# A change to a kernel

A Trainium2 kernel in raw Bass for eight cores. Each change is traced through the code before it is run; then its result is given, and at the end why.

## The inputs

From the reference program:

~~~python
kernel_name = 'mk_conv_preact_d2_conv_nchw256_r2_b7f186'
~~~

The reference program's inputs, by name, type and shape, before any split over the cores:

~~~text
x: float32 [16, 128, 56, 56]
L0_conv_ke_w: float32 [128, 16, 3, 3]
L0_conv_ke_g: float32 [128]
L0_conv_ke_b: float32 [128]
L0_conv_em1_w: float32 [64, 128, 1, 1]
L0_conv_em1_g: float32 [64]
L0_conv_em1_b: float32 [64]
L0_conv_em2_w: float32 [144, 32, 1, 1]
L0_conv_em2_bias: float32 [144]
L0_conv_gn_g: float32 [144]
L0_conv_gn_b: float32 [144]
L0_conv_c1_w: float32 [128, 64, 1, 1]
L0_conv_c1_g: float32 [128]
L0_conv_c1_b: float32 [128]
L0_conv_bn_g: float32 [128]
L0_conv_bn_b: float32 [128]
L0_conv_se1_w: float32 [64, 128, 1, 1]
L0_conv_se1_bias: float32 [64]
L0_conv_se_g: float32 [64]
L0_conv_se_b: float32 [64]
L0_conv_se2_w: float32 [256, 64, 1, 1]
L0_conv_se2_bias: float32 [256]
L1_conv_offset_w: float32 [18, 128, 3, 3]
L1_conv_offset_b: float32 [18]
L1_conv_deform_w: float32 [128, 128, 3, 3]
L1_conv_gn_gamma: float32 [128]
L1_conv_gn_beta: float32 [128]
~~~

## The kernel

This version passes the check below. Parts that the changes do not touch are left out, as marked.

~~~python
from contextlib import ExitStack
from itertools import groupby
import numpy as np
import concourse.bass as bass
from concourse import mybir
from concourse.alu_op_type import AluOpType as ALU
ACT = mybir.ActivationFunctionType
F32 = mybir.dt.float32
F32R = mybir.dt.float32r
BF16 = mybir.dt.bfloat16
I32 = mybir.dt.int32
C = 128
CORES = 8
IMAGES = 2
HW = 56
PIX = HW * HW
PADW = HW + 2
TAPS = 9
ROWS = 8
CHUNKS = HW // ROWS
CPX = ROWS * HW
EPS = 1e-5
BN_SCALE = float(np.float32(1.0) / np.sqrt(np.float32(1.0 + EPS)))
HID = 64
SP = 8
# ... lines 26 to 29 left out
TILES = (HW - WIN) // TSTEP + 1
EDGE = WIN - REACH - 1
SRC = WIN * WIN
START = [0] + [EDGE + TSTEP * i for i in range(TILES - 2)] + [HW - EDGE]
SIZE = [EDGE] + [TSTEP] * (TILES - 2) + [EDGE]
ORDER = list(range(TILES - 2)) + [TILES - 1, TILES - 2]
AXES = 2
OFFCH = AXES * TAPS
REP = 32
CROWS = 5
OFFK = 3 * REP + CROWS
OFF_ROUNDS = ((0, 1, 2, 3), (4, 5, 6))
QUARTER = 32
QUARTERS = C // QUARTER
COLS = 3
STAGED = COLS * QUARTER
# ... lines 46 to 49 left out
SLOW_SRC = SLOW_ROWS * HW
# ... lines 51 to 82 left out
        rows = range(START[ORDER[s]], START[ORDER[s]] + SIZE[ORDER[s]])
# ... lines 84 to 107 left out
def hats_at(g, t):
# ... lines 109 to 111 left out
    first = [q] if q % (TILES * TAPS) == 0 else []
    return first + ([q + 1] if (q + 1) % (TILES * TAPS) else [])
# ... lines 114 to 124 stand in the diff
    out = []
    if c < CHUNKS:
        out += [("ke", n, c, row) for row in range(COLS)] + [("k", n, c), ("c1", n, c), ("v", n, c)]
# ... lines 128 to 136 left out
def work_order():
    ke = lambda n, c: [("ke", n, c, row) for row in range(COLS)] + [("k", n, c)]
    c1 = lambda n, c: [("c1", n, c), ("v", n, c)]
    em1 = lambda n, c: [("em1", n, c), ("h", n, c)]
    em2 = lambda n, c: [("em2", n, c), ("w_stats", n, c)]
    tap = lambda n, c, *ps: [("tap", n, c, p) for p in ps]
    out = [("x_stats", 0), ("x_mean", 0), ("x_scale", 0), ("x_norm", 0), ("x_stats", 1), ("x_mean", 1), ("x_scale", 1),
           ("keep_clock", 10)]
    for c in range(CHUNKS + 2):
        turn = part_b_pieces(0, c)
        if c == 0:
            turn += [*em1(0, 0), ("keep_clock", 8)]
        elif c == 1:
# ... lines 150 to 158 stand in the diff
        rest += ke(1, s)[:1] if conv else []
        rest += [("w_stats", 1, s - 3)] if s >= 3 else []
        rest += ke(1, s)[1:2] if conv else []
# ... lines 162 to 169 left out
    for u in range(CHUNKS * TAPS):
# ... lines 171 to 174 left out
        while rest and spent * (CHUNKS - 1) * TAPS <= u * total:
            spent += cost.get(rest[0][0], 0)
# ... lines 177 to 187 stand in the diff
        early += [("y_relu", 1, c - 1)] if c else []
    steps = len(OFF_ROUNDS) * TAPS
    for u in range(steps):
# ... lines 191 to 200 stand in the diff
    def at(s, t, *stages):
        beside.setdefault((s, t), []).extend(stages)
# ... lines 203 to 244 left out
ORDER_OF_WORK = work_order()
ORDER_PLACE = {stage: i for i, stage in enumerate(ORDER_OF_WORK)}
SMALLS = ("x_mean", "w_mean", "rows", "hidden", "logits", "x1_mean", "d_mean", "far")
SMALL = {stage: i for i, stage in enumerate(stage for stage in ORDER_OF_WORK if stage[0] in SMALLS)}
ROOTS = ("x_scale", "w_scale", "x1_scale", "d_scale")
ROOT = {stage: i for i, stage in enumerate(stage for stage in ORDER_OF_WORK if stage[0] in ROOTS)}
def bank_uses():
    places, latest, taken, held = {}, {}, {}, set()
    beside_deform = [0]
    def take(use, *banks):
        before = []
        for b in banks:
            if latest.get(b) is not None and latest[b] not in before:
                before.append(latest[b])
            latest[b] = use
            taken[b] = len(places)
        places[use] = banks, before
# ... lines 262 to 264 left out
    def ring(use):
# ... lines 266 to 268 left out
        take(use, b)
        return b
# ... lines 271 to 277 stand in the diff
            take(("c1", *at), 2 if at[0] == 0 else 4)
        elif stage == "em1":
# ... lines 280 to 308 left out
BANKS = bank_uses()
class Steps:
    def __init__(self, sem, per):
        self.sem, self.per = sem, per
    def value(self, image, k):
        return image * self.per + k
def build(nc, dram):
    x_d, out_d = dram["x"], dram["out"]
    ctx = ExitStack()
    with ctx:
        def sb(name, shape, dt=F32, scope=ctx):
            return scope.enter_context(nc.sbuf_tensor(name, shape, dt))
        def sem(name, per=0):
            s = ctx.enter_context(nc.semaphore(name))
            return Steps(s, per)
        ident = sb("ident", [C, C])
        pair_avg = sb("pair_avg", [C, C])
        gsel = sb("gsel_sb", [C, C])
        ones = sb("ones_sb", [C, C])
# ... lines 328 to 334 left out
        inv_hi = sb("inv_hi", [C, TAPS, C], F32R)
        inv_lo = sb("inv_lo", [C, TAPS, C], F32R)
# ... lines 337 to 341 left out
        gn3 = sb("gn3", [C, 3, TAPS])
# ... lines 343 to 350 left out
        y_im = sb("y_im", [C, PIX])
# ... lines 352 to 357 left out
        st = sb("st", [C, CHUNKS, 6])
# ... lines 359 to 370 left out
        gw = sb("gw", [C, 3, TAPS])
        sums = sb("sums", [C, 2, IMAGES, CHUNKS])
        gap = sb("gap", [C, 4])
        att = sb("att", [C, 8])
# ... lines 375 to 385 left out
        S = sb("S", [C, s_edge + s_mid])
# ... lines 387 to 390 left out
        x_of = x_0, x_1
        xp_of = xp_0, xp
        vp_of = vp_0, vp
        h_of = h_0, h_im
        k_of = d_im, k_im
        y_of = xp_0[:].rearrange("p h w -> p (h w)")[:, 0:PIX], y_im
# ... lines 397 to 402 left out
        parts_of = (parts_view(d_im[:, 0:3 * CPX]), parts_view(y_im[:, PIX // 2:PIX // 2 + 3 * CPX]))
        rests_of = tuple(ap.rearrange("p (r q) -> p r q", r=rounds)
# ... lines 405 to 411 stand in the diff
        slow_g = S[0:SLOW_SRC, 0:SLOW_CHUNKS * C].rearrange("p (u c) -> p u c", c=C)
        slow_S = gT[0:SLOW_SRC].rearrange("p j c -> p (j c)")[:, 0:2 * CPX].rearrange("p (a q) -> p a q", a=2)
        pair = [ctx.enter_context(nc.psum_tensor(f"pair{i}", [C, 2, 512], F32)) for i in range(4)]
        bank = [pair[i // 2][:, i % 2, :] for i in range(8)]
        small = bank[7]
# ... lines 417 to 419 left out
        x_in = [[sem(f"x_in_{n}_{i}") for i in range(2)] for n in range(IMAGES)]
        coords_in = sem("coords_in")
        out_stored = sem("out_stored")
        pool_set = sem("pool_set")
        vecs_set = sem("vecs_set")
# ... lines 425 to 434 stand in the diff
        x_moments_ready = sem("x_moments_ready")
        x1_moments_ready = sem("x1_moments_ready")
# ... lines 437 to 452 left out
        h_read = sem("h_read", CHUNKS)
        h_ready = sem("h_ready", CHUNKS)
# ... lines 455 to 472 stand in the diff
        off_rest = sem("off_rest", rounds)
        off_mid = sem("off_mid", rounds)
        off_ready = sem("off_ready", rounds)
# ... lines 476 to 511 left out
            return im[:, t // 3 + c * ROWS:t // 3 + c * ROWS + ROWS, t % 3:t % 3 + HW]
        def chunk(im, c, n=C):
# ... lines 514 to 524 stand in the diff
            assert SIZE[b] == TSTEP or at == 0
            return S[0:SRC, at:at + TAPS * SIZE[b] * HW].rearrange("p (t r w) -> p t r w", t=TAPS, w=HW)
# ... lines 527 to 533 left out
        def part_of(i, p):
            rows = SIZE[band_of(i)]
# ... lines 536 to 551 left out
        def of(n, i):
            first = n % IMAGES * 4 + i
# ... lines 554 to 559 left out
        assert STAGED <= C and NORM_ROWS * NORM_PIECES == HW
        def slow_small(m):
# ... lines 562 to 574 stand in the diff
            def load_x(n):
                for i, (lo, hi) in enumerate(((0, HALF * CPX), (HALF * CPX, PIX))):
                    sp.dma_start(x_of[n][:, lo:hi], x_d[n][:, lo:hi]).then_inc(x_in[n][i].sem, 16)
# ... lines 578 to 633 left out
        def _(pool):
# ... lines 635 to 640 left out
            def root(n, i, kind):
                pool.wait_ge(gn_var.sem, i + 1)
                pool.tensor_tensor(rstd[:, of(n, kind)], var[:, of(n, kind)], half_neg[:], ALU.pow
                                   ).then_inc(gn_rstd.sem, 1)
# ... lines 645 to 658 stand in the diff
                if s == 0 and k == 0:
                    pool.wait_ge(xp1_ready.sem, xp1_ready.value(d + 1, 0))
# ... lines 661 to 664 left out
                for j in range(len(group(k))):
                    last = pool.tensor_copy(
                        win[:, w % 2, j * SRC:(j + 1) * SRC].rearrange("p (r w) -> p r w", w=WIN),
                        xp1_of[d][:, y:y + WIN, x + TSTEP * j:x + TSTEP * j + WIN])
                last.then_inc(win_copied.sem, 1)
            def clear_offsets(n):
# ... lines 671 to 691 stand in the diff
                    offsets_split(pool, pool, *at, parts_of[at[0]], rests_of[at[0]])
                elif stage_name == "r_clear":
# ... lines 694 to 718 left out
        def _(act):
            act.wait_ge(pool_set.sem, N_POOL)
            nc.scalar.activation(idle[:, 0:1], half_neg[:], ACT.Relu)
            def normalise_x(n):
                act.wait_ge(xp_scale.sem, n + 1)
                for rows in (slice(0, FIRST_ROWS[n]), slice(FIRST_ROWS[n], HW)):
                    nc.scalar.activation(inner(xp_of[n])[:, rows, :], rows3(x_of[n][:])[:, rows, :], ACT.Identity,
                                         scale=rstd[:, of(n, GN_X)], bias=shift[:, of(n, 0)]
# ... lines 727 to 732 stand in the diff
                                     ).then_inc(xp1_ready.sem, 1)
            def k_relu(n, c):
# ... lines 735 to 738 left out
                nc.scalar.activation(chunk(k_of[n], c), bank[BANKS["ke", n, c][0][0]][:, 0:CPX], ACT.Relu, scale=bns[:, 0:1],
                                     bias=vec("ke_b"), accum_out=sums[:, 0, n, c:c + 1]).then_inc(k_ready.sem, 1)
            def v_scale(n, c):
# ... lines 742 to 747 stand in the diff
                z = bank[BANKS["em1", n, c][0][0]][:, 0:CPX]
                nc.scalar.activation(chunk(h_of[n], c), z, ACT.Relu, scale=bns[:, 2:3], bias=vec("em1_b"))
                if u >= 2:
                    act.wait_ge(h_ready.sem, u - 1)
# ... lines 752 to 760 stand in the diff
                nc.scalar.activation(chunk(y_of[n], i), chunk(y_of[n], i), ACT.Copy, scale=att[:, 0:1]).then_inc(y_scaled.sem, 1)
            def offsets_first(n, i, place, parts):
                rows = len(OFF_ROUNDS[i]) * REP
# ... lines 764 to 769 stand in the diff
                n = SIZE[b] * SIZE[j]
                act.wait_ge(slot_mm.sem, SLOT["sample", i, k] + 1)
                src = bank[BANKS["sample", i, k][0][0]][:, 0:nt * n].rearrange("p (t q) -> p t q", t=nt)
                at = SIZE[b] * START[j]
                nc.scalar.activation(samples_of(i)[:, t0:t0 + nt, at:at + n], src, ACT.Copy,
                                     scale=1.0 if i < ACT_CUTS else -1.0).then_inc(slot_read.sem, 1)
            def read_conv(i, p):
                b = band_of(i)
                _, n, rows = part_of(i, p)
                got = bank[BANKS["conv", i, p][0][0]][:, 0:n]
                to = rows3(d_of[i // TILES])[:, START[b]:START[b] + rows, :]
# ... lines 781 to 814 left out
            def exponentials(n):
                act.wait_ge(logit_ready.sem, n + 1)
                nc.scalar.activation(att[:, 4:6], att[:, 2:4], ACT.Exp).then_inc(exp_ready.sem, 1)
# ... lines 818 to 821 left out
            for stage_name, *at in ORDER_OF_WORK:
# ... lines 823 to 825 left out
                    k_relu(*at)
                elif stage_name == "v":
# ... lines 828 to 837 stand in the diff
                    normalise_x1(at[0], x_of[at[0]], xp1_of[at[0]])
                elif stage_name == "off_split":
# ... lines 840 to 874 left out
        def _(dve):
# ... lines 876 to 885 left out
            def chain(steps, image, first=0):
                count = [first]
                def link(ins):
                    count[0] += 1
                    ins.then_inc(steps.sem, 1)
                    dve.wait_ge(steps.sem, steps.value(image, count[0]))
                return link
# ... lines 893 to 921 left out
            def h_low(n, c):
                u = n * CHUNKS + c
                dve.wait_ge(h_read.sem, u + 1)
                rest = chunk(h_of[n], c)[HID:C]
                nc.vector.tensor_tensor(rest, h_full[:, u % 2, :], rest, ALU.subtract).then_inc(h_ready.sem, 1)
            def w_stats(n, c):
# ... lines 928 to 930 left out
                nc.vector.bn_stats(st2[:, c, :], bank[second][last_tap, 0:CPX]).then_inc(em2_read.sem, 1)
            def w_moments(n):
# ... lines 933 to 940 left out
                nc.vector.tensor_tensor(mvw2[:, 2:3], mvw2[:, 0:1], mvw2[:, 0:1], ALU.mult).then_inc(w_moments_ready.sem, 1)
            def w_var(n):
                group_var(chain(w_chain, n, 2), n, SMALL["w_mean", n], ROOT["w_scale", n], GN_W)
            def w_scale(n):
                link = chain(w_chain, n, 4)
                j = ROOT["w_scale", n]
                gs, _ = norm_small(j)
                dve.wait_ge(gn_rstd.sem, j + 1)
# ... lines 949 to 973 stand in the diff
                    dve.wait_ge(v_ready.sem, v_ready.value(n, CHUNKS))
# ... lines 975 to 997 stand in the diff
                nc.vector.tensor_reduce(gap[:, 0:1], sums[:, 0, n, :], AX, ALU.add)
                link(nc.vector.tensor_reduce(gap[:, 1:2], sums[:, 1, n, :], AX, ALU.add))
                nc.vector.tensor_scalar(gap[:, 2:3], gap[:, 0:1], gap[:, 1:2], 1.0 / PIX, ALU.add, ALU.mult
                                        ).then_inc(gap_ready.sem, 1)
            def attention_hidden(n):
                i = SMALL["hidden", n]
                dve.wait_ge(small_mm.sem, i + 1)
                nc.vector.tensor_scalar(se_t[:, 0:1], small[0:HID, 0:1], vec("se1_bias", HID), bns[0:HID, 4:5],
                                        ALU.add, ALU.mult).then_inc(small_read.sem, 1)
                dve.wait_ge(small_read.sem, i + 1)
                nc.vector.tensor_scalar(se_t[:, 1:2], se_t[:, 0:1], vec("se_b", HID), 0.0, ALU.add, ALU.max
                                        ).then_inc(t_ready.sem, 1)
            def attention_logits(n):
# ... lines 1011 to 1014 left out
                nc.vector.tensor_tensor(att[:, 0:2], small[:, 0:2], vecs[:, b0:b0 + 2], ALU.add).then_inc(small_read.sem, 1)
                dve.wait_ge(small_read.sem, i + 1)
# ... lines 1017 to 1019 left out
            def attention_weights(n):
                link = chain(att_chain, n, 2)
# ... lines 1022 to 1024 left out
                link(nc.vector.tensor_scalar(att[:, 0:2], att[:, 4:6], att[:, 7:8], None, ALU.mult))
            def x1_sum(n, i):
# ... lines 1027 to 1041 stand in the diff
                gs, _ = norm_small(j)
                group_var(chain(x1_chain, n, 2), n, i, j, GN_X1)
                dve.wait_ge(gn_rstd.sem, j + 1)
                nc.vector.tensor_scalar(shift[:, of(n, 1)], gs[:, 0:1], rstd[:, of(n, GN_X1)], -1.0, ALU.mult, ALU.mult
# ... lines 1046 to 1051 stand in the diff
            def offsets_rest(n, i, place, parts, rests):
                rows = len(OFF_ROUNDS[i]) * REP
                dve.wait_ge(off_hi.sem, off_hi.value(n, i + 1))
                nc.vector.scalar_tensor_tensor(rests[0:rows, i, :], place[0:rows, 0:CPX], vec("offset_b", rows), parts[0:rows, 0, i, :],
                                               ALU.add, ALU.subtract).then_inc(off_rest.sem, 1)
            def offsets_reach(n, i, parts):
                rows = len(OFF_ROUNDS[i]) * REP
# ... lines 1059 to 1061 left out
            def far_most():
# ... lines 1063 to 1067 left out
            def far_flag():
                i = SMALL["far",]
                dve.wait_ge(small_mm.sem, i + 1)
                nc.vector.tensor_copy(flag_f[:], small[0:1, 0:1]).then_inc(small_read.sem, 1)
# ... lines 1072 to 1116 left out
            def d_norm(n, i, j):
                link = chain(d_chain, n, 1)
# ... lines 1119 to 1123 left out
                nc.vector.tensor_tensor(shift[:, of(n, 3)], vec("gn_beta"), tmp, ALU.subtract).then_inc(d_scale.sem, 1)
            def final_sum(n, i):
# ... lines 1126 to 1140 stand in the diff
                    normalise_x1(at[0], x_of[at[0]], xp1_of[at[0]])
                elif stage_name == "x1_scale":
                    x1_scale(*at, SMALL["x1_mean", at[0]], ROOT[here])
# ... lines 1144 to 1150 stand in the diff
                    d_norm(*at, SMALL["d_mean", at[0]], ROOT[here])
                elif stage_name == "finish" and at[0] == IMAGES - 1:
                    final_sum(*at)
            dve.wait_ge(flag_set.sem, 1)
            with dve.If(dve.value_load(flag_i[0:1, 0:1], min_val=0, max_val=C) > 0):
                for m in range(IMAGES):
# ... lines 1157 to 1169 left out
                    for c in range(CHUNKS):
# ... lines 1171 to 1184 left out
                        nc.vector.bn_stats(std[:, c, :], bank[5][:, 0:CPX]).then_inc(slow_stats.sem, 1)
# ... lines 1186 to 1189 left out
        def _(pe):
            mm = nc.tensor.matmul
            def bank_free(*use):
                for kind, *at in BANKS[use][1]:
                    if kind in SMALLS:
                        pe.wait_ge(small_read.sem, SMALL[(kind, *at)] + 1)
                    elif kind == "ke":
                        pe.wait_ge(k_ready.sem, k_ready.value(at[0], at[1] + 1))
                    elif kind == "c1":
                        pe.wait_ge(v_ready.sem, v_ready.value(at[0], at[1] + 1))
                    elif kind == "em1":
                        pe.wait_ge(h_read.sem, h_read.value(at[0], at[1] + 1))
                    elif kind == "em2":
# ... lines 1203 to 1208 stand in the diff
                        pe.wait_ge(p_ready.sem, at[0] + 1)
                    elif kind == "sources":
                        pe.wait_ge(win_read.sem, at[0] + 1)
                    else:
                        pe.wait_ge(slot_read.sem, SLOT[(kind, *at)] + 1)
            def keep_clock(times):
                for _ in range(times):
                    mm(bank[0][:, 0:C], pair_avg[:], pair_avg[:], start=True, stop=True)
            def group_mean(kind, ready, image):
                pe.wait_ge(ready.sem, image + 1)
                mm(small[:, 0:3], pair_avg[:], mv[:, kind, :], start=True, stop=True).then_inc(small_mm.sem, 1)
            def kernel_mean(n):
                pe.wait_ge(w_moments_ready.sem, n + 1)
                mm(small[:, 0:3], gsel[:], mvw[:], start=True, stop=False)
# ... lines 1223 to 1229 stand in the diff
                    bank_free("ke", n, c)
                g = next(i for i, cs in enumerate(KE_GROUPS[n]) if c in cs)
# ... lines 1232 to 1234 left out
                place = bank[BANKS["ke", n, c][0][0]]
                for i in range(QUARTERS):
                    seen = stage[KE_BUFFER[n][g]][:, i, :].rearrange("p (h w) -> p h w", w=PADW)[:, top:top + ROWS, 0:HW]
                    last = mm(place[i * QUARTER:(i + 1) * QUARTER, 0:CPX], ke_w[:, i, row, :], seen,
                              start=row == 0, stop=row == COLS - 1)
                if row == COLS - 1:
                    last.then_inc(ke_mm.sem, 1)
            def c1(n, c):
                bank_free("c1", n, c)
                pe.wait_ge(xp_ready.sem, xp_ready.value(n + 1, 0))
                mm(bank[BANKS["c1", n, c][0][0]][:, 0:CPX], c1_w[:], shifted(xp_of[n], 4, c), start=True, stop=True
                   ).then_inc(c1_mm.sem, 1)
            def em1(n, c):
                bank_free("em1", n, c)
                pe.wait_ge(k_ready.sem, k_ready.value(n, c + 1))
                o = bank[BANKS["em1", n, c][0][0]][:, 0:CPX]
                mm(o, em1_w[:, 0, :], shifted(xp_of[n], 4, c), start=True, stop=False)
                mm(o, em1_w[:, 1, :], chunk(k_of[n], c), start=False, stop=True).then_inc(em1_mm.sem, 1)
            def em2(n, c):
                bank_free("em2", n, c)
                pe.wait_ge(h_ready.sem, h_ready.value(n, c + 1))
                first, second = BANKS["em2", n, c][0]
                for o, cols in ((bank[first][:, 0:CPX], slice(0, C)), (bank[second][last_tap, 0:CPX], slice(C, None))):
                    mm(o, em2_hi[:, cols], chunk(h_of[n], c), start=True, stop=False)
                    last = mm(o, em2_lo[:, cols], chunk(h_of[n], c), start=False, stop=True)
                last.then_inc(em2_mm.sem, 1)
# ... lines 1261 to 1268 stand in the diff
                mm(place, inv_lo[:, TAP_ORDER[p], :], chunk(h_of[n], c), start=False, stop=True).then_inc(we_mm.sem, 1)
            def attention_hidden(n):
                pe.wait_ge(gap_ready.sem, n + 1)
                mm(small[0:HID, 0:1], se1_w[:], gap[:, 2:3], start=True, stop=True).then_inc(small_mm.sem, 1)
            def attention_logits(n):
# ... lines 1274 to 1279 stand in the diff
                for j, c in enumerate(OFF_ROUNDS[i]):
                    last = mm(place[j * REP:(j + 1) * REP, 0:CPX], off_w[:, t, :], shifted(x, t, c),
                              start=t == 0, stop=t == TAPS - 1)
                if t == TAPS - 1:
                    last.then_inc(off_mm.sem, 1)
# ... lines 1285 to 1315 left out
            def step(g, t):
# ... lines 1317 to 1336 left out
                    convolution(*share)
                if g < BANDS and t in WIN_AT:
# ... lines 1339 to 1345 stand in the diff
            for stage_name, *at in ORDER_OF_WORK:
                if (stage_name, *at) == ("off", 0, 0, 0):
# ... lines 1348 to 1414 left out
        first = g * per % QUARTER
# ... lines 1416 to 1418 left out
    em1 = np.zeros((C, 2, HID), f)
# ... lines 1420 to 1496 left out
~~~

## The check

Each version is built for the chip and then run in the instruction-level simulator with its race detector on. The run must end, and the outputs must be finite and agree with the reference within bounds. A version can fail by a data race, a semaphore race, a deadlock, NaN or inf, wrong values, a read of memory that it has not written, or a refusal by the build. The simulator fills memory that was never written with NaN and refuses most reads of bytes that still belong to an earlier tile. The race detector takes semaphore waits and drains, with what follows from them, as order. Queue order serves between TensorE's matmuls and transposes, except in the row-tile case below; on another engine it does not order a compute instruction's write after an earlier compute instruction's read, whatever the distance. It also counts as data races, when nothing orders them, two engines on one PSUM bank and 32-partition quadrant, reads included; two matmuls from different row tiles of one tiling mode into one bank and quadrant; and two Pool instructions in which different Q7 cores both read or both write the same 16 partitions, the cores being counted from each operand's start partition. A wait on an engine's compute instruction covers its earlier compute instructions. Most reads of SBUF or PSUM bytes last written under another tensor's name are refused, padding included.

## Change 1, to the kernel above

~~~diff
--- before.py
+++ after.py
@@ -114,11 +114,23 @@
 RING, CONV_WORK = ring_uses()
 SLOT = {use: i for i, use in enumerate(use for step in RING for at in step for use in at)}
 TAP_ORDER = (0, 5, 6, 7, 8, 1, 2, 3, 4)
-PAIR_FIRST, PAIR_SECOND = (1, 3), (2, 4)
-PAIR_ADDED = (3, 5)
-ADDS = TAPS - 1 - len(PAIR_FIRST)
-EARLY = 3
+PAIRS, LAST_PAIRS = ((1, 2, 3), (3, 4, 5)), ((1, 2, 3), (3, 4, 5), (5, 6, 7), (7, 8, 8))
+ADDS = TAPS - 1 - len(PAIRS)
+IMAGE_ADDS = (CHUNKS - 1) * ADDS + TAPS - 1 - len(LAST_PAIRS)
+IMAGE_PAIRS = (CHUNKS - 1) * len(PAIRS) + len(LAST_PAIRS)
+def pairs_of(c):
+    return LAST_PAIRS if c == CHUNKS - 1 else PAIRS
+def second_of(c, p):
+    return next((j for j, pair in enumerate(pairs_of(c)) if pair[1] == p), None)
+def added_at(c):
+    pairs = {first: at for first, _, at in pairs_of(c)}
+    return [(p, pairs.get(p, p)) for p in range(1, TAPS) if second_of(c, p) is None]
+def sums_to(c):
+    return min((c + 1) * ADDS, IMAGE_ADDS)
+EARLY = 4
 BESIDE_OFF = 3
+ROW_BANKS = ((7, 3, 6), (7, 6, 7))
+BY_PE = (1, 3, 5)
 FINISH = CHUNKS
 ACT_CUTS = CHUNKS - EARLY
 def part_b_pieces(n, c):
@@ -150,9 +162,9 @@
             turn = [stage for stage in turn if stage[0] not in ("em1", "h")] + [("x_norm", 1)]
         out += turn
     k = ke(1, 0) + ke(1, 1)
-    out += [("w_moments", 0), *k[0:4], ("w_mean", 0), ("w_var", 0), ("w_scale", 0), ("diag", 0, 0), *c1(1, 0), *k[4:6]]
-    out += [("rows", 0, 0), ("diag", 0, 1), ("weights", 0, 0), *k[6:8], ("rows", 0, 1), ("diag", 0, 2), ("weights", 0, 1)]
-    out += [*c1(1, 1), ("rows", 0, 2), ("weights", 0, 2), *em1(1, 0), ("h_low", 1, 0)]
+    out += [("w_moments", 0), *k[0:4], ("w_mean", 0), ("w_var", 0), ("w_scale", 0), *[("diag", 0, p) for p in range(3)]]
+    out += [*c1(1, 0), *k[4:6], *[("rows", 0, p) for p in range(3)], ("weights", 0, 0), ("weights", 0, 1), ("w_low", 0, 0)]
+    out += [("weights", 0, 2), ("w_low", 0, 1), ("w_low", 0, 2), *k[6:8], *c1(1, 1), *em1(1, 0), ("h_low", 1, 0)]
     rest = []
     for s in range(2, CHUNKS + 2):
         conv, mixed = s < CHUNKS, s <= CHUNKS
@@ -177,11 +189,14 @@
             out += [rest.pop(0)]
     out += [*rest, ("w_stats", 1, CHUNKS - 1)]
     out += [("w_moments", 1), ("w_mean", 1), ("y_relu", 0, CHUNKS - 1), ("gap", 0), ("w_var", 1), ("hidden", 0), ("w_scale", 1)]
-    out += [("logits", 0), ("exp", 0), ("att", 0), ("keep_clock", 30)]
-    out += [("x1_sum", 0, i) for i in range(CHUNKS + 2)]
-    out += [("x1_moments", 0), ("x1_mean", 0), ("keep_clock", 18), ("x1_scale", 0)]
+    out += [("logits", 0), ("exp", 0), ("att", 0), ("keep_clock", 8), ("x1_diag", 0)]
+    out += [("x1_mm", 0, c) for c in BY_PE]
+    for c in range(0, CHUNKS, 2):
+        out += [("x1_dve", 0, c)]
+        out += [("x1_dve", 0, c - 1)] if c else []
+    out += [("x1_moments", 0), ("x1_mean", 0), ("keep_clock", 14), ("x1_scale", 0)]
     out += [("x1_norm", 0, i) for i in range(NORM_PIECES)]
-    out += [("r_clear", 0), ("diag", 1, 0), ("diag", 1, 1), ("diag", 1, 2)]
+    out += [("r_clear", 0), *[("diag", 1, p) for p in range(3)]]
     early = []
     for c in range(EARLY):
         early += tap(1, c, *range(TAPS))
@@ -191,10 +206,11 @@
         i, t = divmod(u, TAPS)
         out += [("off", 0, i, t)]
         if u < BESIDE_OFF:
-            out += [("rows", 1, u), ("weights", 1, u)]
-        else:
-            beside_off = steps - BESIDE_OFF
-            out += early[(u - BESIDE_OFF) * len(early) // beside_off:(u + 1 - BESIDE_OFF) * len(early) // beside_off]
+            out += [("rows", 1, u), ("weights", 1, u), ("w_low", 1, u)]
+        elif u % 2:
+            beside_off = (steps - BESIDE_OFF + 1) // 2
+            v = (u - BESIDE_OFF) // 2
+            out += early[v * len(early) // beside_off:(v + 1) * len(early) // beside_off]
         if t == TAPS - 1:
             out += [("off_split", 0, i)]
     beside = {}
@@ -271,7 +287,9 @@
     step = None
     for stage, *at in ORDER_OF_WORK:
         if stage in SMALLS:
-            take((stage, *at), 7)
+            take((stage, *at), ROW_BANKS[at[0]][at[1]] if stage == "rows" else 7)
+        elif stage == "x1_mm":
+            take((stage, *at), BY_PE.index(at[1]))
         elif stage == "ke" and at[2] == 0:
             take(("ke", *at[:2]), at[1] % 2 if at[0] == 0 else 0)
         elif stage == "c1":
@@ -405,7 +423,7 @@
                          for ap in (d_im[:, 3 * CPX:(3 + rounds) * CPX], k_im[:, 0:rounds * CPX]))
         h_full = y_im[HID:C, 0:2 * CPX].rearrange("p (t q) -> p t q", t=2)
         diag = y_im[:, 2 * CPX:2 * CPX + TAPS * C].rearrange("p (t c) -> p t c", t=TAPS)
-        w_full = y_im[:, 2 * CPX + TAPS * C:2 * CPX + (TAPS + 3) * C].rearrange("p (t c) -> p t c", t=3)
+        w_full = y_im[:, 2 * CPX + TAPS * C:2 * CPX + (TAPS + 6) * C].rearrange("p (b t c) -> p b t c", b=2, t=3)
         slow_x = sampled[:, s_edge:s_edge + CPX]
         slow_y = sampled[:, s_edge + CPX:s_edge + 3 * CPX].rearrange("p (a q) -> p a q", a=2)
         slow_samp = sampled[:, 0:s_edge].rearrange("p (t q) -> p t q", t=TAPS)
@@ -425,10 +443,10 @@
         small_mm = sem("small_mm")
         small_read = sem("small_read")
         x_chain = sem("x_chain", 4)
-        w_chain = sem("w_chain", 7)
+        w_chain = sem("w_chain", 6)
         x1_chain = sem("x1_chain", 4)
-        y_scaled = sem("y_scaled", CHUNKS)
-        x1_part = sem("x1_part", CHUNKS)
+        y_scaled = sem("y_scaled")
+        x1_part = sem("x1_part")
         d_chain = sem("d_chain", 5)
         att_chain = sem("att_chain", 5)
         far_chain = sem("far_chain")
@@ -455,18 +473,23 @@
         em2_mm = sem("em2_mm", CHUNKS)
         em2_read = sem("em2_read", CHUNKS)
         diag_ready = sem("diag_ready", 3)
+        gw_ready = sem("gw_ready")
         w_first = sem("w_first", 3)
         w_ready = sem("w_ready", 3)
         we_mm = sem("we_mm", CHUNKS * TAPS)
         prod_ready = sem("prod_ready", CHUNKS * TAPS)
-        pair_ready = sem("pair_ready", CHUNKS * len(PAIR_ADDED))
-        added = sem("added", CHUNKS * ADDS)
+        pair_ready = sem("pair_ready", IMAGE_PAIRS)
+        added = sem("added", IMAGE_ADDS)
         y_ready = sem("y_ready", CHUNKS)
         gap_ready = sem("gap_ready", 1)
         t_ready = sem("t_ready", 1)
         logit_ready = sem("logit_ready", 1)
         exp_ready = sem("exp_ready", 1)
-        x1_ready = sem("x1_ready", CHUNKS)
+        x1_ready = sem("x1_ready")
+        x1_half = sem("x1_half")
+        x1_mm = sem("x1_mm")
+        x1_kept = sem("x1_kept")
+        att_diag = sem("att_diag")
         r_cleared = sem("r_cleared", 1)
         off_mm = sem("off_mm", rounds)
         off_hi = sem("off_hi", rounds)
@@ -514,11 +537,11 @@
             return im[0:n, c * CPX:(c + 1) * CPX]
         def rows3(ap):
             return ap.rearrange("p (r w) -> p r w", w=HW)
-        PROD_SLOTS = CHUNKS - len(PAIR_ADDED)
+        PROD_SLOTS = CHUNKS - len(PAIRS)
         def prod(n, i):
             return shifted(prod_of[n], 4, i)
-        def add_of(p):
-            return PAIR_FIRST.index(p) if p in PAIR_FIRST else p - 3
+        def add_of(c, p):
+            return [product for product, _ in added_at(c)].index(p)
         def s_of(g):
             b = band_of(g)
             at = 0 if g % 2 == 0 else s_edge
@@ -562,13 +585,16 @@
             return len(SMALL) + 2 * m
         def slow_root(m):
             return len(ROOT) + 2 * m
+        def offsets_third(engine, ops, n, i, parts, rests):
+            rows = len(OFF_ROUNDS[i]) * REP
+            second, third, rest = parts[0:rows, 1, i, :], parts[0:rows, 2, i, :], rests[0:rows, i, :]
+            engine.wait_ge(off_mid.sem, off_mid.value(n, i + 1))
+            ops.tensor_tensor(third, rest, second, ALU.subtract).then_inc(off_ready.sem, 1)
         def offsets_split(engine, ops, n, i, parts, rests):
             rows = len(OFF_ROUNDS[i]) * REP
-            second, third, rest = parts[0:rows, 1, i, :], parts[0:rows, 2, i, :], rests[0:rows, i, :]
             engine.wait_ge(off_rest.sem, off_rest.value(n, i + 1))
-            ops.tensor_copy(second, rest).then_inc(off_mid.sem, 1)
-            engine.wait_ge(off_mid.sem, off_mid.value(n, i + 1))
-            ops.tensor_tensor(third, rest, second, ALU.subtract).then_inc(off_ready.sem, 1)
+            ops.tensor_copy(parts[0:rows, 1, i, :], rests[0:rows, i, :]).then_inc(off_mid.sem, 1)
+            offsets_third(engine, ops, n, i, parts, rests)
         block = ctx.enter_context(nc.Block())
         @block.sync
         def _(sp):
@@ -645,14 +671,22 @@
             def take_wait(i):
                 pool.tensor_tensor(idle[:, i % 4:i % 4 + 1], half_neg[:], half_neg[:], ALU.mult)
             def add(n, c, j):
-                if j < len(PAIR_ADDED):
-                    pool.wait_ge(pair_ready.sem, pair_ready.value(n, c * len(PAIR_ADDED) + j + 1))
+                if j < len(pairs_of(c)):
+                    pool.wait_ge(pair_ready.sem, pair_ready.value(n, c * len(PAIRS) + j + 1))
                 else:
-                    pool.wait_ge(prod_ready.sem, prod_ready.value(n, c * TAPS + j + 4))
+                    pool.wait_ge(prod_ready.sem, prod_ready.value(n, c * TAPS + added_at(c)[j][0] + 1))
                 if j:
                     pool.wait_ge(added.sem, added.value(n, c * ADDS + j))
                 y = rows3(chunk(y_of[n], c))
                 pool.tensor_tensor(y, y, prod(n, (c * ADDS + j) % PROD_SLOTS), ALU.add).then_inc(added.sem, 1)
+            def h_low(n, c, sums):
+                u = n * CHUNKS + c
+                pool.wait_ge(h_read.sem, u + 1)
+                if sums:
+                    pool.wait_ge(added.sem, sums)
+                rest = chunk(h_of[n], c)[HID:C]
+                pool.tensor_tensor(rest, h_full[:, u % 2, :], rest, ALU.subtract).then_inc(h_ready.sem, 1)
+                pool.wait_ge(h_ready.sem, u + 1)
             def windows(g, k):
                 w = WIN_GROUPS * g + k
                 d, s = divmod(g, TILES)
@@ -671,21 +705,24 @@
                 pool.wait_ge(xp1_ready.sem, xp1_ready.value(n + 1, 0))
                 pool.memset(R_of[n][0:3 * REP, :], 0.0).then_inc(r_cleared.sem, 1)
             def x1_first(n, i):
-                pool.wait_ge(y_scaled.sem, y_scaled.value(n, i + 1))
+                pool.wait_ge(y_scaled.sem, i + 1)
                 pool.tensor_tensor(chunk(x_of[n], i), chunk(x_of[n], i), chunk(y_of[n], i), ALU.add).then_inc(x1_part.sem, 1)
             def final_sum(n, i, d, x):
                 pool.wait_ge(d_ready.sem, d_ready.value(n, i + 1))
                 pool.tensor_tensor(chunk(d, i), chunk(d, i), chunk(x, i), ALU.add).then_inc(y2_ready.sem, 1)
+            sums = 0
             kinds = {"x_scale": GN_X, "w_scale": GN_W, "x1_scale": GN_X1, "d_scale": GN_D}
             for stage_name, *at in ORDER_OF_WORK:
                 if stage_name in kinds:
                     root(at[0], ROOT[(stage_name, *at)], kinds[stage_name])
                 elif stage_name == "tap":
                     n, c, p = at
-                    if p in PAIR_ADDED:
-                        add(n, c, PAIR_ADDED.index(p))
-                    if p >= PAIR_ADDED[-1]:
-                        add(n, c, add_of(p))
+                    for j, (_, turn) in enumerate(added_at(c)):
+                        if turn == p:
+                            add(n, c, j)
+                            sums += 1
+                elif stage_name == "h_low" and at[0]:
+                    h_low(*at, sums)
                 elif stage_name == "x1_sum" and at[1] < CHUNKS:
                     x1_first(*at)
                 elif stage_name == "off_split" and at[0]:
@@ -727,6 +764,8 @@
                                          ).then_inc(xp_ready.sem, 1)
             def normalise_x1(n, x, to):
                 act.wait_ge(xp1_scale.sem, n + 1)
+                if n == 0:
+                    act.wait_ge(x1_kept.sem, len(BY_PE))
                 r = slice(0, NORM_ROWS)
                 nc.scalar.activation(inner(to)[:, r, :], rows3(x[:])[:, r, :], ACT.Identity,
                                      scale=rstd[:, of(n, GN_X1)], bias=shift[:, of(n, 1)]
@@ -742,6 +781,15 @@
                 act.wait_ge(c1_mm.sem, c1_mm.value(n, c + 1))
                 nc.scalar.activation(shifted(vp_of[n], 4, c), rows3(bank[BANKS["c1", n, c][0][0]][:, 0:CPX]), ACT.Identity,
                                      scale=bns[:, 1:2], bias=vec("c1_b")).then_inc(v_ready.sem, 1)
+            def w_diag(n, part):
+                if part == 0:
+                    act.wait_ge(gw_ready.sem, n + 1)
+                for t in range(3 * part, 3 * part + 3):
+                    last = nc.scalar.activation(diag[:, t, :], ident[:], ACT.Copy, scale=gw[:, 0, t:t + 1])
+                last.then_inc(diag_ready.sem, 1)
+            def weights_high(n, part):
+                act.wait_ge(small_read.sem, SMALL["rows", n, part] + 1)
+                nc.scalar.activation(inv_hi[:, 3 * part:3 * part + 3, :], w_full[:, part % 2], ACT.Copy).then_inc(w_first.sem, 1)
             def h_relu(n, c):
                 u = n * CHUNKS + c
                 act.wait_ge(em1_mm.sem, u + 1)
@@ -752,9 +800,17 @@
                 nc.scalar.activation(h_full[:, u % 2, :], z[HID:C], ACT.Relu, scale=bns[HID:C, 2:3],
                                      bias=vec("em1_b")[HID:C]).then_inc(h_read.sem, 1)
             def y_relu(n, c):
-                act.wait_ge(added.sem, added.value(n, (c + 1) * ADDS))
+                act.wait_ge(added.sem, added.value(n, sums_to(c)))
                 nc.scalar.activation(chunk(y_of[n], c), chunk(y_of[n], c), ACT.Relu, scale=bns[:, 3:4],
                                      bias=vec("bn_b"), accum_out=sums[:, 1, n, c:c + 1]).then_inc(y_ready.sem, 1)
+            def x1_diag(n):
+                act.wait_ge(att_chain.sem, att_chain.value(n + 1, 0))
+                for j in range(2):
+                    nc.scalar.activation(diag[:, j, :], ident[:], ACT.Copy, scale=att[:, j:j + 1]).then_inc(att_diag.sem, 1)
+            def x1_keep(n, c):
+                i = BY_PE.index(c)
+                act.wait_ge(x1_mm.sem, i + 1)
+                nc.scalar.activation(chunk(x_of[n], c), bank[BANKS["x1_mm", n, c][0][0]][:, 0:CPX], ACT.Copy).then_inc(x1_kept.sem, 1)
             def y_scale(n, i):
                 if i == 0:
                     act.wait_ge(att_chain.sem, att_chain.value(n + 1, 0))
@@ -764,6 +820,9 @@
                 act.wait_ge(off_mm.sem, off_mm.value(n, i + 1))
                 nc.scalar.activation(parts[0:rows, 0, i, :], place[0:rows, 0:CPX], ACT.Identity,
                                      bias=vec("offset_b", rows)).then_inc(off_hi.sem, 1)
+                if n == 0:
+                    act.wait_ge(off_rest.sem, off_rest.value(n, i + 1))
+                    nc.scalar.activation(parts[0:rows, 1, i, :], rests_of[0][0:rows, i, :], ACT.Copy).then_inc(off_mid.sem, 1)
             def read_sample(i, k):
                 b = band_of(i)
                 j, t0, nt = pieces(SIZE[b])[k]
@@ -828,10 +887,18 @@
                     v_scale(*at)
                 elif stage_name == "h":
                     h_relu(*at)
+                elif stage_name == "diag":
+                    w_diag(*at)
+                elif stage_name == "weights":
+                    weights_high(*at)
                 elif stage_name == "y_relu":
                     y_relu(*at)
                 elif stage_name == "exp":
                     exponentials(*at)
+                elif stage_name == "x1_diag":
+                    x1_diag(*at)
+                elif stage_name == "x1_mm":
+                    x1_keep(*at)
                 elif stage_name == "x1_sum" and at[1] < CHUNKS:
                     y_scale(*at)
                 elif stage_name == "x1_norm" and at[1] == 0:
@@ -949,25 +1016,24 @@
                 nc.vector.tensor_scalar(gw[:, 0, :], gn3[:, 0, :], rstd[:, of(n, GN_W)], None, ALU.mult)
                 link(nc.vector.tensor_scalar(gw[:, 2, :], gn3[:, 2, :], gs[:, 0:1], None, ALU.subtract))
                 link(nc.vector.tensor_tensor(gw[:, 2, :], gw[:, 2, :], gw[:, 0, :], ALU.mult))
-                link(nc.vector.tensor_tensor(gw[:, 1, :], gw[:, 2, :], gn3[:, 1, :], ALU.add))
-            def w_diag(n, part):
-                for t in range(3 * part, 3 * part + 3):
-                    last = nc.vector.tensor_scalar(diag[:, t, :], ident[:], gw[:, 0, t:t + 1], None, ALU.mult)
-                last.then_inc(diag_ready.sem, 1)
+                nc.vector.tensor_tensor(gw[:, 1, :], gw[:, 2, :], gn3[:, 1, :], ALU.add).then_inc(gw_ready.sem, 1)
             def weights(n, part):
+                i = SMALL["rows", n, part]
                 taps = slice(3 * part, 3 * part + 3)
-                i = SMALL["rows", n, part]
+                rows = bank[BANKS["rows", n, part][0][0]]
                 dve.wait_ge(small_mm.sem, i + 1)
-                if n or part:
-                    dve.wait_ge(w_ready.sem, w_ready.value(n, part))
+                if n or part >= 2:
+                    dve.wait_ge(w_ready.sem, w_ready.value(n, part - 1))
                 nc.vector.tensor_tensor(
-                    w_full.rearrange("p t (g s) -> p t g s", s=SP), small[:, 0:3 * C].rearrange("p (t g s) -> p t g s", t=3, s=SP),
+                    w_full[:, part % 2].rearrange("p t (g s) -> p t g s", s=SP),
+                    rows[:, 0:3 * C].rearrange("p (t g s) -> p t g s", t=3, s=SP),
                     em2_w[:].rearrange("p (t g) -> p t g", t=TAPS)[:, taps, :].unsqueeze(3).broadcast_to([C, 3, KGROUPS, SP]),
                     ALU.mult).then_inc(small_read.sem, 1)
-                dve.wait_ge(small_read.sem, i + 1)
-                nc.vector.tensor_copy(inv_hi[:, taps, :], w_full).then_inc(w_first.sem, 1)
+            def weights_low(n, part):
+                taps = slice(3 * part, 3 * part + 3)
                 dve.wait_ge(w_first.sem, w_first.value(n, part + 1))
-                nc.vector.tensor_tensor(inv_lo[:, taps, :], w_full, inv_hi[:, taps, :], ALU.subtract).then_inc(w_ready.sem, 1)
+                nc.vector.tensor_tensor(inv_lo[:, taps, :], w_full[:, part % 2], inv_hi[:, taps, :], ALU.subtract
+                                        ).then_inc(w_ready.sem, 1)
             def tap(n, c, p):
                 t, u = TAP_ORDER[p], c * TAPS + p
                 if u == 0:
@@ -975,23 +1041,25 @@
                 dve.wait_ge(we_mm.sem, we_mm.value(n, u + 1))
                 if p == 0:
                     to = rows3(chunk(y_of[n], c))
-                elif p in PAIR_SECOND:
-                    if c:
-                        dve.wait_ge(pair_ready.sem, pair_ready.value(n, (c - 1) * len(PAIR_ADDED) + PAIR_SECOND.index(p) + 1))
-                    to = prod(n, PROD_SLOTS + PAIR_SECOND.index(p))
+                elif second_of(c, p) is not None:
+                    pairs_before = c * len(PAIRS) + second_of(c, p)
+                    if pairs_before >= len(PAIRS):
+                        dve.wait_ge(pair_ready.sem, pair_ready.value(n, pairs_before - len(PAIRS) + 1))
+                    to = prod(n, PROD_SLOTS + pairs_before % len(PAIRS))
                 else:
-                    i = c * ADDS + add_of(p)
+                    i = c * ADDS + add_of(c, p)
                     if i >= PROD_SLOTS:
                         dve.wait_ge(added.sem, added.value(n, i - PROD_SLOTS + 1))
                     to = prod(n, i % PROD_SLOTS)
                 place = bank[BANKS["tap", n, u][0][0]]
                 nc.vector.scalar_tensor_tensor(to, rows3(place[:, 0:CPX]), gw[:, 1, t:t + 1],
                                                shifted(vp_of[n], t, c), ALU.add, ALU.mult).then_inc(prod_ready.sem, 1)
-                if p in PAIR_ADDED:
-                    j = PAIR_ADDED.index(p)
-                    dve.wait_ge(prod_ready.sem, prod_ready.value(n, c * TAPS + PAIR_SECOND[j] + 1))
-                    first = prod(n, (c * ADDS + j) % PROD_SLOTS)
-                    nc.vector.tensor_tensor(first, first, prod(n, PROD_SLOTS + j), ALU.add).then_inc(pair_ready.sem, 1)
+                for j, (first, second, turn) in enumerate(pairs_of(c)):
+                    if turn == p:
+                        dve.wait_ge(prod_ready.sem, prod_ready.value(n, c * TAPS + second + 1))
+                        sum_to = prod(n, (c * ADDS + add_of(c, first)) % PROD_SLOTS)
+                        nc.vector.tensor_tensor(sum_to, sum_to, prod(n, PROD_SLOTS + j % len(PAIRS)), ALU.add
+                                                ).then_inc(pair_ready.sem, 1)
             def attention_gap(n):
                 link = chain(att_chain, n)
                 dve.wait_ge(y_ready.sem, y_ready.value(n, CHUNKS))
@@ -1027,15 +1095,31 @@
                 x = x_of[n]
                 if 1 <= i <= CHUNKS:
                     c = i - 1
-                    dve.wait_ge(x1_part.sem, x1_part.value(n, c + 1))
+                    dve.wait_ge(x1_part.sem, c + 1)
                     nc.vector.scalar_tensor_tensor(chunk(x, c), chunk(k_of[n], c), att[:, 1:2], chunk(x, c), ALU.mult, ALU.add
                                                    ).then_inc(x1_ready.sem, 1)
                 if i >= 2:
                     c = i - 2
-                    dve.wait_ge(x1_ready.sem, x1_ready.value(n, c + 1))
+                    dve.wait_ge(x1_ready.sem, CHUNKS - len(BY_PE) + c + 1)
                     last = nc.vector.bn_stats(st[:, c, :], chunk(x, c))
                     if c == CHUNKS - 1:
                         chain(x1_chain, n)(last)
+            def x1_dve(c):
+                x = x_of[0]
+                if c in BY_PE:
+                    dve.wait_ge(x1_kept.sem, BY_PE.index(c) + 1)
+                    last = nc.vector.bn_stats(st[:, c, :], chunk(x, c))
+                else:
+                    i = c // 2
+                    nc.vector.scalar_tensor_tensor(chunk(x, c), chunk(y_of[0], c), att[:, 0:1], chunk(x, c), ALU.mult, ALU.add
+                                                   ).then_inc(x1_half.sem, 1)
+                    dve.wait_ge(x1_half.sem, i + 1)
+                    nc.vector.scalar_tensor_tensor(chunk(x, c), chunk(k_of[0], c), att[:, 1:2], chunk(x, c), ALU.mult, ALU.add
+                                                   ).then_inc(x1_ready.sem, 1)
+                    dve.wait_ge(x1_ready.sem, i + 1)
+                    last = nc.vector.bn_stats(st[:, c, :], chunk(x, c))
+                if c == BY_PE[-1]:
+                    chain(x1_chain, 0)(last)
             def x1_moments(n):
                 moments(chain(x1_chain, n, 1), st[:], MV_X1, x1_moments_ready)
             def x1_scale(n, i, j):
@@ -1046,6 +1130,8 @@
                                         ).then_inc(xp1_scale.sem, 1)
             def normalise_x1(n, x, to):
                 dve.wait_ge(xp1_scale.sem, n + 1)
+                if n == 0:
+                    dve.wait_ge(x1_kept.sem, len(BY_PE))
                 r = slice(NORM_ROWS, HW)
                 nc.vector.tensor_scalar(inner(to)[:, r, :], rows3(x[:])[:, r, :], rstd[:, of(n, GN_X1)], shift[:, of(n, 1)],
                                         ALU.mult, ALU.add).then_inc(xp1_ready.sem, 1)
@@ -1126,15 +1212,17 @@
                 d = d_of[n]
                 dve.wait_ge(d_ready.sem, d_ready.value(n, i + 1))
                 nc.vector.tensor_tensor(chunk(d, i), chunk(d, i), chunk(x_of[n], i), ALU.add).then_inc(y2_ready.sem, 1)
-            stages = {"x_stats": x_stats, "x_scale": x_scale, "h_low": h_low, "w_stats": w_stats,
-                      "w_moments": w_moments, "w_var": w_var, "w_scale": w_scale, "diag": w_diag, "weights": weights, "tap": tap,
+            stages = {"x_stats": x_stats, "x_scale": x_scale, "w_stats": w_stats,
+                      "w_moments": w_moments, "w_var": w_var, "w_scale": w_scale, "weights": weights, "w_low": weights_low, "tap": tap,
                       "gap": attention_gap, "hidden": attention_hidden, "logits": attention_logits,
-                      "att": attention_weights, "x1_sum": x1_sum, "x1_moments": x1_moments, "far_most": far_most, "far_flag": far_flag,
+                      "att": attention_weights, "x1_sum": x1_sum, "x1_dve": lambda n, c: x1_dve(c), "x1_moments": x1_moments, "far_most": far_most, "far_flag": far_flag,
                       "step": step, "d_moments": d_moments}
             for stage_name, *at in ORDER_OF_WORK:
                 here = (stage_name, *at)
                 if stage_name in stages:
                     stages[stage_name](*at)
+                elif stage_name == "h_low" and at[0] == 0:
+                    h_low(*at)
                 elif here == ("x_norm", 0):
                     prepare()
                 elif stage_name == "x1_norm" and at[1]:
@@ -1144,7 +1232,7 @@
                 elif stage_name == "off_split":
                     offsets_rest(*at, bank[BANKS[("off", *at)][0][0]], parts_of[at[0]], rests_of[at[0]])
                     if at[0] == 0:
-                        offsets_split(dve, nc.vector, *at, parts_of[0], rests_of[0])
+                        offsets_third(dve, nc.vector, *at, parts_of[0], rests_of[0])
                 elif stage_name == "off_reach":
                     offsets_reach(*at, parts_of[at[0]])
                 elif stage_name == "d_scale":
@@ -1203,6 +1291,8 @@
                         pe.wait_ge(em2_read.sem, em2_read.value(at[0], at[1] + 1))
                     elif kind == "tap":
                         pe.wait_ge(prod_ready.sem, prod_ready.value(at[0], at[1] + 1))
+                    elif kind == "x1_mm":
+                        pe.wait_ge(x1_kept.sem, BY_PE.index(at[1]) + 1)
                     elif kind == "off":
                         pe.wait_ge(off_rest.sem, off_rest.value(at[0], at[1] + 1))
                     elif kind == "hats":
@@ -1223,7 +1313,8 @@
                 mm(small[:, 0:3], gsel[last_tap], mvw2, start=False, stop=True).then_inc(small_mm.sem, 1)
             def kernel_rows(n, part):
                 pe.wait_ge(diag_ready.sem, diag_ready.value(n, part + 1))
-                mm(small[:, 0:3 * C], ones[:], diag[:, 3 * part:3 * part + 3, :].rearrange("p t c -> p (t c)"), start=True, stop=True
+                place = bank[BANKS["rows", n, part][0][0]]
+                mm(place[:, 0:3 * C], ones[:], diag[:, 3 * part:3 * part + 3, :].rearrange("p t c -> p (t c)"), start=True, stop=True
                    ).then_inc(small_mm.sem, 1)
             def ke(n, c, row):
                 if row == 0:
@@ -1261,8 +1352,9 @@
             def tap(n, c, p):
                 u = c * TAPS + p
                 bank_free("tap", n, u)
+                if u < TAPS:
+                    pe.wait_ge(w_ready.sem, w_ready.value(n, TAP_ORDER[p] // 3 + 1))
                 if u == 0:
-                    pe.wait_ge(w_ready.sem, w_ready.value(n, 3))
                     pe.wait_ge(h_ready.sem, h_ready.value(n, CHUNKS))
                 place = bank[BANKS["tap", n, u][0][0]][:, 0:CPX]
                 mm(place, inv_hi[:, TAP_ORDER[p], :], chunk(h_of[n], c), start=True, stop=False)
@@ -1274,6 +1366,14 @@
                 pe.wait_ge(t_ready.sem, n + 1)
                 mm(small[:, 0:1], se2_w[:, 0, :], se_t[:, 1:2], start=True, stop=True)
                 mm(small[:, 1:2], se2_w[:, 1, :], se_t[:, 1:2], start=True, stop=True).then_inc(small_mm.sem, 1)
+            def x1_sums(n, c):
+                bank_free("x1_mm", n, c)
+                place = bank[BANKS["x1_mm", n, c][0][0]][:, 0:CPX]
+                mm(place, ident[:], chunk(x_of[n], c), start=True, stop=False)
+                pe.wait_ge(att_diag.sem, 1)
+                mm(place, diag[:, 0, :], chunk(y_of[n], c), start=False, stop=False)
+                pe.wait_ge(att_diag.sem, 2)
+                mm(place, diag[:, 1, :], chunk(k_of[n], c), start=False, stop=True).then_inc(x1_mm.sem, 1)
             def offsets(n, i, t, x, place):
                 if i == 0 and t == 0:
                     pe.wait_ge(xp1_ready.sem, xp1_ready.value(n + 1, 0))
@@ -1339,7 +1439,7 @@
                     transposes(g, WIN_AT.index(t))
             stages = {"ke": ke, "c1": c1, "em1": em1, "em2": em2, "rows": kernel_rows, "w_mean": kernel_mean, "tap": tap,
                       "hidden": attention_hidden, "logits": attention_logits, "far": far_count, "step": step,
-                      "keep_clock": keep_clock}
+                      "x1_mm": x1_sums, "keep_clock": keep_clock}
             means = {"x_mean": (MV_X, x_moments_ready), "x1_mean": (MV_X1, x1_moments_ready),
                      "d_mean": (MV_D, d_moments_ready)}
             pe.wait_ge(pair_in.sem, 16)
~~~

### Trace

1. Hunks in the diff's order.
 - Constants: `PAIRS`, `LAST_PAIRS`, `ADDS`, `IMAGE_ADDS`, `sums_to`, `EARLY = 4`, `ROW_BANKS`, `BY_PE`.
 - `work_order`: image 0's rows are issued as three, then weights; `x1_sum` of image 0 becomes `x1_diag`, `x1_mm`, `x1_dve`; early taps go only on odd `u`.
 - `bank_uses`: rows take banks 7,3,6 and 7,6,7; `x1_mm` takes 0,1,2.
 - `w_full` gains a second buffer.
 - Semaphores: `w_chain` 6, `y_scaled`, `x1_part` and `x1_ready` without image base, new `gw_ready`, `x1_half`, `x1_mm`, `x1_kept`, `att_diag`.
 - Pool: table-driven adds, and `h_low` for image 1.
 - ACT: `w_diag`, `weights_high`, `x1_diag`, `x1_keep`, second offset part of image 0.
 - DVE: `weights_low`, pairing, `x1_dve`, `offsets_third`. PE: row bank, per-part `w_ready`, `x1_sums`.

2. Counts of products. With `CHUNKS` 7 and `TAPS` 9, `ADDS` = 8-2 = 6, `IMAGE_ADDS` = 36+4 = 40, `IMAGE_PAIRS` = 12+4 = 16. `added_at(0)` is (1,3),(3,5),(5,5),(6,6),(7,7),(8,8): six adds. `added_at(6)` is (1,3),(3,5),(5,7),(7,8): four. `sums_to(6)` = min(42,40) = 40, exactly what Pool increments, so the last `y_relu` is released and image 1's base is right.

3. Product slots. `PROD_SLOTS` = 5. In chunk 0, p=8 has i=5, slot 0, and DVE waits `added` 1. In chunk 3, p=5 has i=20, slot 0, wait 16. In chunk 6, p=1 has i=36, slot 1, wait 32, which covers i=31; p=7 has i=39, slot 4, wait 35. Each wait names the add that read the slot, and that add belongs to an earlier stage, so no cycle forms.

4. Second slots in the last chunk. p=2,4,6,8 give `pairs_before` 12,13,14,15, slots 5,6,5,6, waits 11,12,13,14. Pair 13 is added at turn 3, before p=6 writes slot 5; pair 14 at turn 5, before p=8. The pair add reads `PROD_SLOTS + j % 2`, the same slot since c*2 is even. At turn 8 DVE waits for `prod_ready` c*9+9, its own just-issued product. Pool's j=3 waits pair 16. This matches.

5. Does Pool's `h_low` race between Q7 cores? It starts at partition 64, so core 0 serves partitions 64-79 there, against core 4 in a 128-partition add. The GPSIMD page of the Trainium skill says that consecutive Pool instructions are no barrier between cores. Before it stands `pool.wait_ge(added.sem, sums)`, with `sums` the number of adds issued so far, all in image 0, so no base is missing. After it stands `pool.wait_ge(h_ready.sem, u + 1)`. For `h_low(1,0)` `sums` is 0. The last printed Pool work before is the root for `w_scale` 0: its `gn_rstd` releases DVE, then `gw_ready`, then ACT's `w_diag(0,·)`, and ACT's later `h_relu(1,0)` gives `h_read` 8. Ordered.

6. `h_ready` now has two incrementing engines. Can Pool's eighth pass DVE's seventh? Pool needs `h_read` 8, from em1(1,0); PE issues that after em2(0,6), whose wait is `h_ready` 7. So DVE's seventh comes first. ACT's waits of u-1 keep the two `h_full` buffers safe. DVE's first write of `y_im` for image 1 follows `we_mm`, which follows PE's wait for `h_ready` 14, so Pool has read `h_full` by then.

7. `w_full`: 2048 to 2048+768 = 2816 of 3136 columns, in bounds. Image 0: parts 0 and 1 fill buffers 0 and 1; part 2 waits `w_ready` 1, given by `w_low(0,0)`, which itself waited for ACT's `w_first` 1. For image 1, part 0 the wait is value(1,-1) = 2, yet buffer 0 was last read by part 2 of image 0. Is this one short? DVE's `w_low(0,2)` waited `w_first` 3, covering ACT; and between them PE's tap waits `w_ready` 3 and DVE waits that tap's `we_mm`, which covers DVE's own read. The number is low but the order exists. Part 1 waits 3, part 2 waits 4, correct.

8. `gw`. The last write increments `gw_ready` and DVE does not wait on it, while taps read `gw[:,1]`. The route is `gw_ready` to ACT `diag_ready`, PE rows, DVE `small_read`, ACT `w_first`, DVE `w_ready`, PE `we_mm`, then DVE. Closed. `w_chain` now has links 5 and 6 from 4, matching 6 per image. ACT reads `ident` after `gw_ready`; DVE previously read it at this place without a wait of its own, and any wait DVE had made is inherited.

9. Row banks. `kernel_rows` prints no `bank_free`; the PE dispatch is left out. For image 0 the printed chain is broad: `diag_ready` comes from ACT after `h_relu(0,6)` and after DVE's last em2 statistics, so readers of parts A's banks are done. The following users see rows as a kind in `SMALLS` and wait its `small_read`. For image 1, whether bank 6 is free beside the offset rounds rests on left-out bank lines. PE's tap waits: p=0 needs part 0, p=1 (tap 5) part 1, p=2 (tap 6) part 2; later taps are covered.

10. x1 of image 0. `x1_diag` writes `diag[:,0:2]` in `y_im` after `att_chain` 5; rows(0) were consumed long before. PE waits `att_diag` 1 and 2 before each use; the first matmul needs x and `ident` only, old data. Each group of three starts once in its own bank. ACT's `x1_keep` writes chunk c after `x1_mm`, so PE has read it. The later `keep_clock(14)` writes bank 0, but `x1_mean` before it waits moments that follow DVE's `x1_kept` waits. DVE order is 0,2,1,4,3,6,5; c=5 closes the chain with one increment, covering earlier `bn_stats`. `x1_ready` gets 4, and image 1 waits 4+c+1. `y_scaled` and `x1_part` are now incremented by image 1 only, from 0.

11. Could `normalise_x1` run while y or k is still read by PE? Both engines wait `x1_kept` 3, so all nine matmuls are done. `w_diag(1,0)` overwrites `diag` on ACT after ACT's own waits for `x1_mm` 3. Operand dtypes of `xp_0` and `d_im` are left out; `em1_w` multiplies both kinds already, and the float32 output lives in `d_im`, so float32 is likely.

12. Offsets of image 0: ACT gives `off_hi`, DVE `off_rest`, ACT `off_mid`, DVE `off_ready`. It alternates without a cycle, and SP's wait on `off_ready` inherits ACT's write. Image 1 keeps the Pool route. Early list: 18 steps, `beside_off` = 8, u = 3,5,...,17 gives v 0 to 7, so the whole list is emitted. The `diag` columns that y chunks 2 and 3 overwrite were read by rows before the DVE weights waits.

13. Weighing. No printed fault was found. The riskiest access is Pool's `h_low` from partition 64, closed by `pool.wait_ge(added.sem, sums)` and the wait on `h_ready` after it. The remaining doubt is the bank map for rows(1,1) and unseen users of `y_im`'s tail; a race would be the likeliest failure. The forecast is a pass.

Verdict before the run: it passes the check (chance of passing: 79 in 100).

### Result

The version passed the check. It also gave the right result on a Trainium2 chip.

## Why change 1 passed

A near version failed with a data race:

~~~text
PsumBankConflict: PSUM bank conflict (core 0): Activation READ(pair0) and the earlier DVE READ(pair0) both use PSUM bank 0, partitions 0-31, and nothing orders them: the earlier instruction is DVE instruction #206 and engine Activation is only synchronized with DVE instructions through #199.
Prior Instruction I-10674 : DVE BNStats wait:S[x1_mm]>=1 out=[dt.float32@st_set+6:[[42, 128], [1, 6]]] in=[dt.float32@pair0_set:[[1024, 128], [1, 448]]] 
Current Instruction I-1246 : ACT Activation wait:S[x1_mm]>=1 out=[dt.float32@x_0_set+448:[[3136, 128], [1, 448]]] in=[dt.float32@pair0_set:[[1024, 128], [1, 448]], 0, 1, 0] func=ActivationFunctionType.Copy  update:S[x1_kept]++1
~~~

From that version to this one:

~~~diff
--- before.py
+++ after.py
@@ -1108,6 +1108,6 @@
                 x = x_of[0]
                 if c in BY_PE:
-                    dve.wait_ge(x1_mm.sem, BY_PE.index(c) + 1)
-                    last = nc.vector.bn_stats(st[:, c, :], bank[BANKS["x1_mm", 0, c][0][0]][:, 0:CPX])
+                    dve.wait_ge(x1_kept.sem, BY_PE.index(c) + 1)
+                    last = nc.vector.bn_stats(st[:, c, :], chunk(x, c))
                 else:
                     i = c // 2
@@ -1294,5 +1294,4 @@
                     elif kind == "x1_mm":
                         pe.wait_ge(x1_kept.sem, BY_PE.index(at[1]) + 1)
-                        pe.wait_ge(x1_moments_ready.sem, 1)
                     elif kind == "off":
                         pe.wait_ge(off_rest.sem, off_rest.value(at[0], at[1] + 1))
~~~

The near version broke at `x1_mm` of image 0. PE sums three terms into banks 0, 1 and 2. In `x1_keep`, ACT waits `x1_mm` `i + 1` and copies the bank into `chunk(x_of[n], c)`. DVE also needs the sum for `bn_stats`. In this version it runs `dve.wait_ge(x1_kept.sem, BY_PE.index(c) + 1)` and reads `chunk(x, c)` in SBUF, so it touches none of these banks and ACT's write is ordered before its read.

The near version waited `x1_mm` in DVE too and read the bank. The message shows both instructions waiting `x1_mm` >= 1, both reading `pair0`, with ACT synchronized only through DVE #199 while the read is #206. The rule, in the message and the PSUM page: two engines may not use one bank and 32-partition quadrant at once, even if both only read. One semaphore releasing two engines orders neither against the other.

With ACT the only reader, `bank_free` needs just `x1_kept` before the bank is reused, so dropping the `x1_moments_ready` wait is sound.

The PSUM page measured ScalarE and VectorE reads colliding on trn2 with an error and wrong data; the near version on a chip is not run. The passing version gave the right result there.

The trace in hindsight. The forecast was right. Step 10 is the one that bears on the near version's fault: it follows ACT's `x1_keep`, DVE's `x1_kept` waits and the chunk order 0,2,1,4,3,6,5. It uses ACT's `x1_mm` wait for the SBUF chunk and DVE's `x1_kept` waits for the reuse of bank 0, but never asks whether ACT and DVE could read one bank together, the near version's fault. 

Step 9 (bank 6 for `rows`, no printed `bank_free`), step 11 (operand types called likely) and step 12 (SP's wait on `off_ready`) rested on left-out lines. The pass settles, for the simulator, the doubts of step 13 about the bank map and the tail of `y_im`.

To carry over. When a matmul result in PSUM gains a second reader on another engine, check that a wait orders the two reads or that the second reads an SBUF copy after the first engine's semaphore; a shared wait on the matmul orders neither.
